# A change to a kernel

A Trainium2 kernel in raw Bass. Each change is traced through the code before it is run; then its result is given, and at the end why.

## The inputs

From the reference program:

~~~python
kernel_name = 'mk_xattn_seq_d4_seqx_r4_e2b37e'
~~~

The reference program's inputs, by name, type and shape:

~~~text
x: float32 [2, 1024, 256]
ctx_1024: float32 [2, 77, 256]
itok_BxS_0_255: int32 [2, 1024]
mask_Bx1x1xS2_if1: int32 [2, 1, 1, 77]
L0_xattn_w_qkv: float32 [256, 768]
L0_xattn_b_qkv: float32 [768]
L0_xattn_w_ckv: float32 [256, 512]
L0_xattn_b_ckv: float32 [512]
L0_xattn_g1: float32 [256]
L0_xattn_be1: float32 [256]
L0_xattn_g2: float32 [256]
L0_xattn_be2: float32 [256]
L0_xattn_gf: float32 [256]
L0_xattn_bf: float32 [256]
L0_xattn_w1: float32 [256, 1024]
L0_xattn_b1: float32 [1024]
L0_xattn_w2: float32 [1024, 256]
L0_xattn_b2: float32 [256]
L1_xattn_Wq: float32 [3, 256, 256]
L1_xattn_bq: float32 [3, 256]
L1_xattn_Wk: float32 [3, 256, 256]
L1_xattn_bk: float32 [3, 256]
L1_xattn_Wv: float32 [3, 256, 256]
L1_xattn_bv: float32 [3, 256]
L1_xattn_gamma: float32 [3, 256]
L1_xattn_beta: float32 [3, 256]
L1_xattn_Wff: float32 [3, 256, 256]
L1_xattn_bff: float32 [3, 256]
L2_xattn_gamma_q: float32 [256]
L2_xattn_gamma_kv: float32 [256]
L2_xattn_Wq: float32 [256, 256]
L2_xattn_Wk: float32 [256, 256]
L2_xattn_Wv: float32 [256, 256]
L2_xattn_Wo: float32 [256, 256]
L3_xattn_wv: float32 [16, 16]
L3_xattn_wk: float32 [16, 16]
L3_xattn_wq: float32 [16, 16]
L3_xattn_w_out: float32 [256, 256]
L3_xattn_b_out: float32 [256]
L3_xattn_g1: float32 [256]
L3_xattn_beta1: float32 [256]
L3_xattn_w_ff1: float32 [256, 1024]
L3_xattn_b_ff1: float32 [1024]
L3_xattn_w_ff2: float32 [1024, 256]
L3_xattn_b_ff2: float32 [256]
L3_xattn_g2: float32 [256]
L3_xattn_beta2: float32 [256]
~~~

## The kernel

This version passes the check below. Parts that the changes do not touch are left out, as marked.

~~~python
from contextlib import ExitStack
import concourse.bass as bass
from concourse import mybir
F32 = mybir.dt.float32
F32R = mybir.dt.float32r
BF16 = mybir.dt.bfloat16
I32 = mybir.dt.int32
ALU = mybir.AluOpType
ACT = mybir.ActivationFunctionType
AX = mybir.AxisListType
ds = bass.ds
B, T, D, F, SC = 2, 1024, 256, 1024, 77
P = 128
TOK = B * T
NT = TOK // P
TB = T // P
CH = 512
NC = TOK // CH
KT = D // P
ROWS_L0 = ["bv", "bcv", "b2", "g1", "be1", "g2", "be2", "gf", "bf"]
# ... lines 21 to 23 left out
COLS = {"L0q": 0, "L0k": 2, "L0c": 4, "L0f": 6, "L1q": 14, "L1k": 20, "L3f": 26}
# ... lines 25 to 29 left out
Q_RUNS = [(0, 3), (0, 2), (0, 1)]
K_RUNS = [(0, 3), (1, 3), (2, 3)]
K16 = 96
M_ROWS = 3
# ... lines 34 to 40 left out
        self.step, self.var_ready, self.std_ready, self.normed = s
# ... lines 42 to 50 left out
class KeyMaskSems:
    def __init__(self, s):
        self.row_ready, self.turned, self.row_cast, self.stored, self.spread = s
# ... lines 54 to 60 stand in the diff
         self.max_ready, self.max_split, self.cleared, self.sending) = s[0:11]
        self.loaded = s[11:18]
class FeatureItem:
    def __init__(self, mms, n, func, bias, src, dst):
        self.mms, self.n, self.func, self.bias, self.src, self.dst = mms, n, func, bias, src, dst
class ValueItem:
    def __init__(self, mms, p, row, g, dst):
        self.mms, self.p, self.row, self.g, self.dst = mms, p, row, g, dst
class KeyTile:
    def __init__(self, c, kind, j, diag, q0, first, last, index):
        self.c, self.kind, self.j, self.diag, self.q0 = c, kind, j, diag, q0
# ... lines 72 to 74 left out
        self.dh, self.n, self.ctx, self.self, self.causal = dh, n, ctx, self_keys, causal
        self.window, self.scale, self.masked, self.query_mask = window, scale, masked, query_mask
class MaxRows:
    def __init__(self, sems):
        self.total, self.sems = [0] * len(sems), sems
class Weights:
    def __init__(self, qkv=None, ckv=None, w1=None, w2=None, out=None, bd=None):
        self.qkv, self.ckv, self.w1, self.w2, self.out, self.bd = qkv, ckv, w1, w2, out, bd
# ... lines 83 to 85 left out
def program(nc, ctx, a, out):
    def sb(name, shape, dt=F32):
        return ctx.enter_context(nc.sbuf_tensor(name, shape, dt))
    def lasting(prefix, n):
        return [ctx.enter_context(nc.semaphore(f"{prefix}_{i}")) for i in range(n)]
    sets = [[ctx.enter_context(nc.semaphore(f"set{r}_{i}")) for i in range(SEMAPHORES)] for r in range(3)]
    taken = {}
    def sems(stage, kind, count):
        n = taken.get(stage, 0)
        taken[stage] = n + count
        assert taken[stage] <= SEMAPHORES
        return kind(sets[stage % 3][n:n + count])
# ... lines 98 to 100 left out
    Y = sb("y_tok", [P, NT * D])
    XT = sb("x_feat", [P, NT * D])
    WA = sb("w_even", [P, 6656])
    WB = sb("w_odd", [P, 4096])
    RA = sb("rows_even", [P, len(ROWS_L0), D])
    RB = sb("rows_odd", [P, len(ROWS_L1), D])
    STK = sb("stacks", [P, 2, 8192], F32R)
    VS = sb("v_group", [P, 2, 1152])
    OT = sb("o_feat", [P, CH])
    OD = sb("o_denom", [64, CH])
    SCR = sb("scratch", [P, CH])
    MB = sb("mask_rows", [P, TOK], BF16)
    COL = sb("cols", [P, NCOLS])
    CTXN = sb("ctx_tok", [P, B, D])
    CTXT = sb("ctx_feat", [P, KT, B * SC])
# ... lines 116 to 129 left out
    MP = sb("neg_max_parts", [32, 3, 3, P], BF16)
    MPR = sb("neg_max_parts_r", [16, 3, 2, P], F32R)
# ... lines 132 to 134 left out
    KB = sb("key_bias", [P, NT])
# ... lines 136 to 141 left out
    PS = ctx.enter_context(nc.psum_tensor("banks", [P, 8, CH], F32))
    X2 = X[:, :, :].rearrange("p t d -> p (t d)")
    Y3 = Y[:, :].rearrange("p (t d) -> p t d", d=D)
    XTF = XT[:, :].rearrange("p (k n) -> p k n", k=KT)
    PB = XT[:, :].rearrange("p (s r h n) -> p s r h n", s=2, r=2, h=2)
    Q3 = dram("q_parts", (B * 2, 3, 16, 8, T), BF16)
    K3 = dram("k_parts", (B * 2, 3, 16, 8, T), BF16)
    C3 = dram("kctx_parts", (B, 2, 3, 16, 8, SC), BF16)
    Q2 = dram("q_parts_r", (2, B * D, T), F32)
    K2 = dram("k_parts_r", (2, B * D, T), F32)
    C2 = dram("kctx_parts_r", (2, B * D, SC), F32)
    V16 = dram("v16", (B, 4, P, 9, 128), F32)
    V64 = dram("v64", (B, 2, P, 8, 128), F32)
# ... lines 155 to 157 left out
    def next_stage(e, who):
# ... lines 159 to 161 left out
        if who == "gpsimd":
            for sem in sets[(stages[who] - 1) % 3]:
                e.sem_clear(sem)
    def need(e, sem, value):
        if not (isinstance(value, int) and value <= 0):
            e.wait_ge(sem, value)
    def wview(W, off, k, n):
        return W[:, off:off + k * n].rearrange("p (k n) -> p k n", k=k)
    W0 = Weights(qkv=wview(WA, 0, KT, 768), ckv=wview(WA, 1536, KT, 512),
                         w1=wview(WA, 2560, KT, F), w2=wview(WA, 4608, F // P, D))
    W1 = [{n: wview(WB, (l % 2 * 4 + j) * 512, KT, D) for j, n in enumerate("qkvf")} for l in range(3)]
    W2 = {n: wview(WB, 2048 + j * 512, KT, D) for j, n in enumerate("qkvo")}
    W3 = Weights(w1=wview(WA, 0, KT, F), w2=wview(WA, 2048, F // P, D), out=wview(WA, 4096, KT, D),
                         bd=[WA[:, 4608 + 128 * j:4608 + 128 * (j + 1)] for j in range(5)])
    def row(R, names, name):
        return R[:, names.index(name), :]
# ... lines 178 to 194 left out
    def load_block2(e):
        for n in "qkvo":
            e.dma_start(W2[n], kp(a["W2" + n])).then_inc(ld.w2, 16)
    def load_block3(e):
        e.dma_start(RA[:, 0:8, :], a["rows23"].partition_broadcast(P)).then_inc(ld.w3, 16)
        for w, n in ((W3.w1, "w3_1"), (W3.w2, "w3_2"), (W3.out, "w3_out")):
            e.dma_start(w, kp(a[n])).then_inc(ld.w3, 16)
        e.wait_ge(ld.cleared, 1)
        for j, n in enumerate("qkv"):
            for h in range(8):
                e.dma_start(W3.bd[j][16 * h:16 * h + 16, 16 * h:16 * h + 16], a["w3" + n]).then_inc(ld.w3, 16)
# ... lines 206 to 233 left out
    def ln(stage):
        return sems(stage, NormSems, 4)
    def ln_vector(e, s, src, dst, g, b, mode, eps, nt=NT, p=P, per=4):
        n = 0
        for t in range(nt):
            e.bn_stats(STATS[0:p, t, :], src[0:p, t, :]).then_inc(s.step, 1)
        n += nt
        e.wait_ge(s.step, n)
        for t in range(nt):
            e.bn_aggr(MV[0:p, t, :], STATS[0:p, t, :]).then_inc(s.step, 1)
        n += nt
        e.wait_ge(s.step, n)
        mean, var = MV[0:p, 0:nt, 0], MV[0:p, 0:nt, 1]
        if mode == "rms":
            e.tensor_tensor(VE[0:p, 0:nt], mean, mean, ALU.mult).then_inc(s.step, 1)
            e.wait_ge(s.step, n + 1)
            e.scalar_tensor_tensor(VE[0:p, 0:nt], VE[0:p, 0:nt], eps, var, ALU.add, ALU.add).then_inc(s.var_ready, 1)
            n += 1
        elif mode == "unbiased":
            e.tensor_scalar(VE[0:p, 0:nt], var, D / (D - 1.0), None, ALU.mult).then_inc(s.var_ready, 1)
        else:
            e.tensor_scalar(VE[0:p, 0:nt], var, eps, None, ALU.add).then_inc(s.var_ready, 1)
        e.wait_ge(s.std_ready, 1)
        if mode == "unbiased":
            e.tensor_scalar(SD[0:p, 0:nt], SD[0:p, 0:nt], eps, None, ALU.add).then_inc(s.step, 1)
            n += 1
            e.wait_ge(s.step, n)
        e.reciprocal(RS[0:p, 0:nt], SD[0:p, 0:nt]).then_inc(s.step, 1)
        n += 1
        e.wait_ge(s.step, n)
        for c in range(nt // per):
            for t in range(per * c, per * c + per):
                if mode == "rms":
                    e.tensor_scalar(dst[0:p, t, :], src[0:p, t, :], RS[0:p, t:t + 1], None, ALU.mult).then_inc(s.step, 1)
                else:
                    e.tensor_scalar(dst[0:p, t, :], src[0:p, t, :], MV[0:p, t, 0:1], RS[0:p, t:t + 1],
                                    ALU.subtract, ALU.mult).then_inc(s.step, 1)
            n += per
            e.wait_ge(s.step, n)
# ... lines 273 to 276 left out
            else:
                e.tensor_tensor(d, d, gb, ALU.mult).then_inc(s.step, 1)
                n += 1
                e.wait_ge(s.step, n)
                e.tensor_tensor(d, d, b[0:p, :].unsqueeze(1).broadcast_to([p, per, D]), ALU.add).then_inc(s.normed, 1)
    def ln_scalar(e, s, nt=NT, p=P):
        e.wait_ge(s.var_ready, 1)
        e.activation(SD[0:p, 0:nt], VE[0:p, 0:nt], ACT.Sqrt).then_inc(s.std_ready, 1)
    def turn_tensor(e, s, src, ready=None, ctx_taken=None):
# ... lines 286 to 294 left out
    def turn_scalar(e, s):
        for c in range(NC):
            for k in range(KT):
                e.wait_ge(s.turned, 2 * c + k + 1)
                e.activation(XTF[:, k, c * CH:(c + 1) * CH], PS[:, 2 * c + k, :], ACT.Copy).then_inc(s.taken, 1)
    def tokens(src3):
        return lambda t, k: src3[:, t, k * P:(k + 1) * P]
    def turn_ctx_tensor(e, s, src, ready=None, value=1):
        if ready is not None:
            e.wait_ge(ready, value)
        for b in range(B):
            for k in range(KT):
                e.transpose(PS[:, 7, (k * B + b) * P:(k * B + b) * P + SC], src[0:SC, b, k * P:(k + 1) * P],
                            ID[0:SC, 0:SC]).then_inc(s.turned, 1)
    def turn_ctx_scalar(e, s):
        e.wait_ge(s.turned, B * KT)
        e.activation(CTXT[:, :, :].rearrange("p k (b n) -> p k b n", b=B),
# ... lines 312 to 338 stand in the diff
            ins.then_inc(s.step, 1)
            steps += 1
            e.wait_ge(s.step, steps)
# ... lines 342 to 354 stand in the diff
            else:
                r = v.row[0:v.p, :].rearrange("p (h w) -> p h w", h=hv)
                e.tensor_tensor(dst, src, r, ALU.add).then_inc(s.v_taken, 1)
# ... lines 358 to 398 stand in the diff
                else:
                    mms = [(w[:, k, off + m * P:off + (m + 1) * P], XTF[:, k, c * CH:(c + 1) * CH]) for k in range(KT)]
                its.append(FeatureItem(
                    mms=mms, n=CH, func=func, bias=0.0 if bias is None else COL[:, bias + m:bias + m + 1],
                    src=lambda x: x,
                    dst=lambda k, b=b, m=m, h=half: dst(k, b, m)[:, h * CH:(h + 1) * CH]))
        return its
    def c_items(w, off, dst, bias, func, diag=False):
        its = []
        for m in range(KT):
            if diag:
                mms = [(w, CTXT[:, m, :])]
            else:
                mms = [(w[:, k, off + m * P:off + (m + 1) * P], CTXT[:, k, :]) for k in range(KT)]
            its.append(FeatureItem(
                mms=mms, n=B * SC, func=func, bias=0.0 if bias is None else COL[:, bias + m:bias + m + 1],
                src=lambda x: x.rearrange("p (b n) -> p b n", b=B),
                dst=lambda k, m=m: dst(k, m)))
        return its
    q3_dst = lambda k, b, m: Q3[b * 2 + m, k].rearrange("d h n -> (d h) n")
    k3_dst = lambda k, b, m: K3[b * 2 + m, 2 - k].rearrange("d h n -> (d h) n")
    c3_dst = lambda k, m: C3[:, m, 2 - k].rearrange("b d h n -> (d h) b n")
# ... lines 421 to 430 stand in the diff
        return its
    def vc_items(w, off, rowv, dst, ngroup, diag=False):
        its = []
        for b in range(B):
            lhs = [CTXT[:, k, b * SC:(b + 1) * SC] for k in range(KT)]
            if diag:
                mms = [(slice(k * P, (k + 1) * P), [(lhs[k], w)]) for k in range(KT)]
            else:
                mms = [(slice(0, D), [(lhs[k], w[:, k, off:off + D]) for k in range(KT)])]
            its.append(ValueItem(mms=mms, p=SC, row=rowv, g=ngroup,
                                       dst=dst[b, :, 0:SC, 0, :].rearrange("g p w -> p g w")))
        return its
    m_rows = MaxRows(lasting("max_rows_slot", 3))
    def attention(stage, dh, groups, ctx_keys=False, self_keys=False, causal=False, window=False, scale=1.0,
                  masked=False, query_mask=False, constants_kept=False):
        A = Attention(dh=dh, n=groups, ctx=ctx_keys, self_keys=self_keys, causal=causal, window=window, scale=scale,
                            masked=masked, query_mask=query_mask)
        A.s = sems(stage, AttentionSems, 18)
        A.nh = 4 if dh == 16 else 2
        A.slots = (3 if self_keys else 7) if dh == 16 else (2 if self_keys else 3)
        A.turn = 3
        A.loop = self_keys and not masked
        A.ahead = 1 if self_keys else 2
        A.pairs = A.nh // 2
        A.tiles = []
        for c in range(2):
            n_self = 0 if not self_keys else 4 * (c + 1) if causal else TB
            keys = [("ctx", 0)] * ctx_keys + [("self", j) for j in range(n_self)]
            for i, (kind, j) in enumerate(keys):
                diag = causal and kind == "self" and j >= 4 * c
                A.tiles.append(KeyTile(c=c, kind=kind, j=j, diag=diag, q0=P * (j - 4 * c) if diag else 0,
                                               first=i == 0, last=i == len(keys) - 1, index=len(A.tiles)))
        A.nt = len(A.tiles)
        A.nt0 = sum(t.c == 0 for t in A.tiles)
        A.steps = A.nt * A.pairs
        A.chunks = []
# ... lines 467 to 472 left out
        A.outs = ("E",) if dh == 16 else ("D", "E")
        A.parts = 3 if dh == 16 else 2
        A.work = [order(A, r) for r in range(-1, A.n + 1)]
        A.rows_before = list(m_rows.total)
# ... lines 477 to 479 left out
        A.loads = q_loads + kv_loads * self_keys
        A.first_loads = (13 if dh == 16 else 4) * (not self_keys)
        A.constants_kept = constants_kept
        return A
    def order(A, r):
# ... lines 485 to 487 left out
        if r == -1:
            return [products(1) + m + (products(2) if A.ahead == 2 else [])]
        if r == A.n:
            return [[("C", -1, 1)] + [(w, -1, 1) for w in A.outs]]
        o = [[] for _ in range(A.nt + 1)]
        if r > 0:
            o[0].append(("C", -1, 1))
        if A.ahead == 2 and r + 1 < A.n:
            o[0] += m
# ... lines 497 to 503 stand in the diff
        o[min(A.nt0 + 1, A.nt)].insert(0, ("C", 0, 0))
        o[min(A.nt0 + 2, A.nt)] += [(w, 0, 0) for w in A.outs]
        if A.ahead == 1 and r + 1 < A.n:
            o[span] = m + o[span]
        return o
    def numbered(A, i, r):
        def count(k):
            return sum(x[0] != "C" for items in A.work[k + 1] for x in items)
# ... lines 512 to 515 left out
        for items in A.work[r + 1]:
            row = []
# ... lines 518 to 539 left out
    VS1 = VS[:, :, :].rearrange("p u n -> p (u n)")
    V_SLOTS = [VS[:, 0, :], VS[:, 1, :], WB[:, 2048:2048 + 1152]]
    def slot16(A, u):
        if A.self:
            at = u * (2048 + 2 * (P + T))
            q, k = STK1[:, at:at + 2048], STK1[:, at + 2048:at + 2048 + 2 * (P + T)]
        else:
            q, k = STK1[:, (u + 1) * 2048:(u + 2) * 2048], STK1[:, 0:2048]
        return q.bitcast(BF16).rearrange("p (h n) -> p h n", h=4), \
            k.bitcast(BF16).rearrange("p (h n) -> p h n", h=4 if A.self else 32)
    def slot64(A, u):
        if A.self:
            return [STK1[:, u * 8192 + 2048 * i:u * 8192 + 2048 * (i + 1)].rearrange("p (h n) -> p h n", h=2)
                    for i in range(4)]
        q = [STK1[:, u * 4096 + 2048 * i:u * 4096 + 2048 * (i + 1)] for i in range(2)]
        return [x.rearrange("p (h n) -> p h n", h=2) for x in q] + \
            [STK1[:, 12288 + 1024 * i:12288 + 1024 * (i + 1)].rearrange("p (h n) -> p h n", h=8) for i in range(2)]
    def head_of_k(A, g, h):
# ... lines 558 to 579 stand in the diff
        else:
# ... lines 581 to 618 stand in the diff
    def fill(e, where, value):
        e.memset(where, value)
        e.drain()
    def clear_slots(e, A):
        s = A.s
        if A.ctx:
            for u in range(A.slots if A.self else 1):
                fill(e, V_SLOTS[u][:, 0:P] if A.self else VS1[:, 0:A.n * P], 0.0)
        for u in range(0 if A.constants_kept else A.slots):
# ... lines 628 to 634 left out
            else:
                qa, qb, ka, kb = (x.bitcast(F32) for x in slot64(A, u))
# ... lines 637 to 643 left out
        e.drain().then_inc(s.cleared, 1)
    def attention_gpsimd(e, A):
# ... lines 646 to 648 left out
        def run(i, r):
# ... lines 650 to 656 left out
            for part in range(A.parts):
                if A.dh == 16:
                    dst, src = slot16(A, u)[0][K16 + part:K16 + part + 1], MP[0:32, k % 3, part, :]
                else:
                    dst, src = slot64(A, u)[1][64 + part:65 + part].bitcast(F32), MPR[0:16, k % 3, part, :].bitcast(F32)
                e.dma_start(dst.rearrange("o h (t n) -> o (h t) n", n=P), src).then_inc(m_rows.sems[k % 3], 16)
        each_step(A, e, run)
    def attention_tensor(e, A):
        s = A.s
        def chunk(w, dg, k, n, bank, i, r):
            need(e, s.chunk_free, n - 1)
            if w == "A":
# ... lines 669 to 671 left out
                kind, h, qt, half = A.chunks[k]
                q, keys = slot16(A, v) if A.dh == 16 else slot64(A, v)[0::2]
                rows = K16 if A.dh == 16 else P
# ... lines 675 to 686 left out
                else:
                    wide = min(CH, (qt + 1) * P - half * CH) if A.causal else CH
                    diag = A.causal and qt // 4 == half
                    k0 = half * CH + (P if A.dh == 16 else 0)
# ... lines 691 to 698 left out
            else:
                e.wait_ge(s.copied, (i * A.turn + (r + dg)) * 2 + (k + 1))
                rows = OT[:, :] if w == "E" else OD[:, :]
# ... lines 702 to 705 left out
        def scores(t, pair, i, r):
            st = t.index * A.pairs + pair
            need(e, s.gated if A.window else s.p_ready, (i * A.turn + r) * A.steps + (st - 1))
            for hh in range(2):
# ... lines 710 to 712 left out
                if A.dh == 16:
                    q, k = slot16(A, slot_of(A, r))
                    rows = K16 + M_ROWS * (not A.window)
                    k0 = 0 if t.kind == "ctx" else P + t.j * P
# ... lines 717 to 720 left out
                else:
                    qa, qb, ka, kb = slot64(A, slot_of(A, r))
# ... lines 723 to 795 left out
    def attention_vector(e, A):
# ... lines 797 to 878 left out
        def run(i, r):
            g = i * A.turn + r
            for idx, items in enumerate(numbered(A, i, r)):
# ... lines 882 to 884 left out
                for w, dg, k, n, bank in items:
                    if w == "C":
# ... lines 887 to 890 left out
                        e.tensor_copy(OT[:, :], PS[:, 4 + k if A.dh == 16 else 4, :]).then_inc(s.copied, 1)
# ... lines 892 to 925 left out
    def ffn_scalar(e, s, func, col):
        for i in range(NC * MT_F):
# ... lines 928 to 930 left out
            e.activation(HID[:, m, :], PS[:, i % 4, :], func, bias=COL[:, col + m:col + m + 1]).then_inc(s.hid_ready, 1)
# ... lines 932 to 951 left out
    def square_vector(e, s, bias=None, leaky=None):
        if bias is not None:
            add_row(e, bias)
        for j in range(NT // 2):
# ... lines 956 to 960 left out
            else:
                y = SCR[:, :].rearrange("p (t d) -> p t d", t=2)
                z = OT[:, :].rearrange("p (t d) -> p t d", t=2)
                e.tensor_tensor(y, o, leaky.unsqueeze(1).broadcast_to([P, 2, D]), ALU.add).then_inc(s.taken2, 1)
# ... lines 965 to 985 left out
    turn = lambda n: sems(n, TurnSems, 2)
    sq = lambda n: sems(n, SquareSems, 2)
    ff = lambda n: sems(n, FeedForwardSems, 4)
    mk = lambda n: sems(n, KeyMaskSems, 5)
    L = [6 + 5 * l for l in range(3)]
    at0 = attention(3, 16, 8, ctx_keys=True, self_keys=True, causal=True, scale=0.25)
    at1 = [attention(L[0] + 2, 64, 4, ctx_keys=True, scale=0.125, masked=True, query_mask=True)] + \
          [attention(L[l] + 2, 64, 4, self_keys=True, scale=0.125, masked=True, query_mask=True, constants_kept=l == 2)
           for l in (1, 2)]
    at2 = attention(23, 16, 8, ctx_keys=True, window=True, scale=0.25)
    at3 = attention(28, 16, 8, ctx_keys=True, scale=0.0625, masked=True)
    p0, p1, p2, p3 = project(2), [project(l + 1) for l in L], project(22), project(27)
# ... lines 998 to 1003 left out
    tn2, tn2c, tn2o = turn(21), turn(21), turn(24)
    tn3, tn3c, tn3o, tn3f = turn(26), turn(26), turn(29), turn(31)
# ... lines 1006 to 1024 stand in the diff
    @block.sync
    def _(e):
        nxt = lambda: next_stage(e, "sync")
# ... lines 1028 to 1035 stand in the diff
        nxt()
        nxt()
        load_block3(e)
        for l in range(3):
# ... lines 1040 to 1046 left out
            n = B if l == 0 else NT
# ... lines 1048 to 1050 left out
            e.dma_start(km.rearrange("(t p) -> t p", p=p), KZB[0:n, 0:p]).then_inc(m.stored, 16)
            e.wait_ge(m.stored, 16)
            e.dma_start(MB[:, 0:n * p], km.partition_broadcast(P)).then_inc(m.spread, 16)
# ... lines 1054 to 1061 stand in the diff
            nxt()
            nxt()
        e.dma_start(VS[:, :, :].rearrange("p u n -> p (u n)")[:, 0:TOK].bitcast(I32),
                    a["idx"].rearrange("b t -> (b t)").partition_broadcast(P)).then_inc(ld.masks, 16)
# ... lines 1066 to 1073 stand in the diff
        nxt()
        nxt()
# ... lines 1076 to 1083 stand in the diff
        nxt()
        nxt()
# ... lines 1086 to 1088 left out
        for c in range(NC):
            e.wait_ge(ln3o.normed, c + 1)
            e.dma_start(o[:, 4 * c:4 * c + 4, :], X[:, 4 * c:4 * c + 4, :]).then_inc(ld.out, 16)
        e.wait_ge(ld.out, 16 * NC)
    @block.gpsimd
    def _(e):
# ... lines 1095 to 1104 left out
        e.memset(WA[:, 4608:4992], 0.0).then_inc(ld.cleared, 1)
# ... lines 1106 to 1121 left out
        attention_gpsimd(e, at3)
# ... lines 1123 to 1125 left out
    def _(e):
        nxt = lambda: next_stage(e, "tensor")
        nxt()
# ... lines 1129 to 1135 stand in the diff
        turn_tensor(e, tn0f, tokens(Y3), ln0f.normed)
        nxt()
        ffn_tensor(e, ff0, W0.w1, W0.w2)
        nxt()
        for l in range(3):
            turn_tensor(e, tn1[l], tokens(X))
            n, p = (B, SC) if l == 0 else (NT, P)
            e.wait_ge(m1[l].row_ready, 1)
# ... lines 1144 to 1150 stand in the diff
            turn_tensor(e, tn1f[l], tokens(X), ln1[l].normed)
            nxt()
            square_tensor(e, sq1[l], W1[l]["f"])
            nxt()
# ... lines 1155 to 1161 stand in the diff
        turn_tensor(e, tn2o, tokens(Y3))
        nxt()
        square_tensor(e, sq2, W2["o"])
        nxt()
# ... lines 1166 to 1172 stand in the diff
        turn_tensor(e, tn3o, tokens(Y3))
        nxt()
        square_tensor(e, sq3, W3.out)
# ... lines 1176 to 1178 left out
        ffn_tensor(e, ff3, W3.w1, W3.w2)
        nxt()
    @block.scalar
    def _(e):
        nxt = lambda: next_stage(e, "scalar")
        nxt()
        turn_ctx_scalar(e, tn0c)
# ... lines 1186 to 1192 stand in the diff
        ln_scalar(e, ln02)
        ln_scalar(e, ln0f)
        turn_scalar(e, tn0f)
        nxt()
        ffn_scalar(e, ff0, ACT.Gelu, COLS["L0f"])
        nxt()
        for l in range(3):
            turn_scalar(e, tn1[l])
            n, p = (B, SC) if l == 0 else (NT, P)
# ... lines 1202 to 1208 stand in the diff
            ln_scalar(e, ln1[l])
            turn_scalar(e, tn1f[l])
            nxt()
            nxt()
        ln_scalar(e, ln2c, B, SC)
        turn_ctx_scalar(e, tn2c)
# ... lines 1215 to 1221 stand in the diff
        turn_scalar(e, tn2o)
        nxt()
        nxt()
# ... lines 1225 to 1231 stand in the diff
        turn_scalar(e, tn3o)
        nxt()
# ... lines 1234 to 1237 left out
        ffn_scalar(e, ff3, ACT.Relu, COLS["L3f"])
# ... lines 1239 to 1241 left out
    def _(e):
        nxt = lambda: next_stage(e, "vector")
# ... lines 1244 to 1250 stand in the diff
        add_attention(e)
        ln_vector(e, ln02, X, Y3, row(RA, ROWS_L0, "g2"), row(RA, ROWS_L0, "be2"), "layer", 1e-5)
        e.drain()
        ln_vector(e, ln0f, Y3, Y3, row(RA, ROWS_L0, "gf"), row(RA, ROWS_L0, "bf"), "layer", 1e-5)
        nxt()
        ffn_vector(e, ff0, row(RA, ROWS_L0, "b2"))
        nxt()
        for l in range(3):
# ... lines 1259 to 1265 stand in the diff
            add_attention(e)
            ln_vector(e, ln1[l], X, X, row(RB, ROWS_L1, f"gamma{l}"), row(RB, ROWS_L1, f"beta{l}"), "unbiased", 1e-8)
            nxt()
            square_vector(e, sq1[l], leaky=row(RB, ROWS_L1, f"bff{l}"))
# ... lines 1270 to 1274 left out
        for j in range(2):
            e.tensor_copy(W3.bd[3 + j].rearrange("p (d h) -> p d h", h=8), W3.bd[j].rearrange("p (h d) -> p d h", h=8))
        e.wait_ge(ld.masks, 16)
        ix = VS[:, :, :].rearrange("p u n -> p (u n)")[:, 0:TOK]
        e.tensor_scalar(ix, ix.bitcast(I32), POS[:, 0:1], None, ALU.subtract)
        e.drain()
        e.tensor_tensor(ix, ix, ix, ALU.mult)
# ... lines 1282 to 1288 stand in the diff
        nxt()
        square_vector(e, sq2)
        nxt()
# ... lines 1292 to 1298 stand in the diff
        nxt()
        square_vector(e, sq3, bias=r3("bout"))
# ... lines 1301 to 1341 left out
~~~

## The check

Each version is built for the chip and then run in the instruction-level simulator with its race detector on. The run must end, and the outputs must be finite and agree with the reference within bounds. A version can fail by a data race, a semaphore race, a deadlock, NaN or inf, wrong values, a read of memory that it has not written, or a refusal by the build. The simulator fills memory that was never written with NaN and refuses most reads of bytes that still belong to an earlier tile.

## Change 1, to the kernel above

~~~diff
--- before.py
+++ after.py
@@ -54,7 +54,7 @@
 class ProjectSems:
     def __init__(self, s):
         self.product, self.evacuated, self.split, self.step, self.v_product, self.v_taken, self.v_ready = s[0:7]
-        self.stored, self.v_stored = s[7:9], s[9:11]
+        self.stored, self.v_stored, self.first_part = s[7:11], s[11:13], s[13]
 class AttentionSems:
     def __init__(self, s):
         (self.s_ready, self.p_ready, self.gated, self.pv_tile, self.copied, self.chunk_ready, self.chunk_free,
@@ -312,27 +312,45 @@
                      PS[:, 7, :].rearrange("p (k b n) -> p k b n", k=KT, b=B)[:, :, :, 0:SC],
                      ACT.Copy).then_inc(s.taken, 1)
     RBUF = Y[:, 0:1024].rearrange("p (s n) -> p s n", s=2)
-    P3 = Y[:, 1024:2560].bitcast(BF16).rearrange("p (s k n) -> p s k n", s=2, k=3)
-    VT = Y[:, 2560:3584].rearrange("p (s n) -> p s n", s=2)
-    P2 = STK[:, 0, 0:2048].rearrange("p (s k n) -> p s k n", s=2, k=2)
-    def project_tensor(e, s, feat, vals):
-        for i, it in enumerate(feat):
-            need(e, s.evacuated, i - 3)
-            for j, (l, r) in enumerate(it.mms):
-                m = e.matmul(PS[0:P, i % 4, 0:it.n], l, r, start=(j == 0), stop=(j == len(it.mms) - 1))
-            m.then_inc(s.product, 1)
-        for i, v in enumerate(vals):
-            need(e, s.v_taken, i - 3)
-            for sl, mms in v.mms:
-                for j, (l, r) in enumerate(mms):
-                    m = e.matmul(PS[0:v.p, 4 + i % 4, sl], l, r, start=(j == 0), stop=(j == len(mms) - 1))
-            m.then_inc(s.v_product, 1)
-    def project_scalar(e, s, feat):
-        for i, it in enumerate(feat):
+    P3 = Y[:, 1024:4096].bitcast(BF16).rearrange("p (s k n) -> p s k n", s=4, k=3)
+    P2 = [x.rearrange("p (k n) -> p k n", k=2) for x in
+          [Y[:, 1024 * i:1024 * (i + 1)].bitcast(F32R) for i in (1, 2, 3)] + [STK[:, 1, 0:1024]]]
+    VT = [SCR[:, :], OT[:, :]]
+    def part(parts, i, k, n):
+        return P3[:, i % 4, k, 0:n] if parts == 3 else P2[i % 4][:, k, 0:n]
+    def in_order(sections):
+        nf = nv = 0
+        for feat, vals in sections:
+            for it in feat:
+                yield True, it, nf
+                nf += 1
+            for v in vals:
+                yield False, v, nv
+                nv += 1
+    def project_tensor(e, s, sections):
+        for is_feature, it, i in in_order(sections):
+            if is_feature:
+                need(e, s.split, i - 3)
+                for j, (l, r) in enumerate(it.mms):
+                    m = e.matmul(PS[0:P, i % 4, 0:it.n], l, r, start=(j == 0), stop=(j == len(it.mms) - 1))
+                m.then_inc(s.product, 1)
+            else:
+                need(e, s.v_taken, i - 3)
+                for sl, mms in it.mms:
+                    for j, (l, r) in enumerate(mms):
+                        m = e.matmul(PS[0:it.p, 4 + i % 4, sl], l, r, start=(j == 0), stop=(j == len(mms) - 1))
+                m.then_inc(s.v_product, 1)
+    def project_scalar(e, s, sections, parts):
+        for is_feature, it, i in in_order(sections):
+            if not is_feature:
+                continue
             e.wait_ge(s.product, i + 1)
             need(e, s.split, i - 1)
             e.activation(RBUF[:, i % 2, 0:it.n], PS[:, i % 4, 0:it.n], it.func, bias=it.bias).then_inc(s.evacuated, 1)
-    def project_vector(e, s, feat, vals, parts, relu):
+            if i >= 4:
+                e.wait_ge(s.stored[i % 4], 16 * parts * (i // 4))
+            e.activation(part(parts, i, 0, it.n), PS[:, i % 4, 0:it.n], it.func, bias=it.bias).then_inc(s.first_part, 1)
+    def project_vector(e, s, sections, parts, relu):
         steps = 0
         def step(ins):
             nonlocal steps
@@ -342,13 +360,13 @@
         vw = 32 if parts == 3 else 64
         hv = D // (16 if parts == 3 else 64)
         if parts == 3:
-            step(e.memset(VT[:, :, :], 1.0))
-        def value(i):
-            v = vals[i]
+            e.memset(VT[0], 1.0)
+            step(e.memset(VT[1], 1.0))
+        def value(v, i):
             e.wait_ge(s.v_product, i + 1)
             if i >= 2:
                 e.wait_ge(s.v_stored[i % 2], 16 * (i // 2))
-            dst = VT[0:v.p, i % 2, 0:hv * vw].rearrange("p (h w) -> p h w", w=vw)[:, :, 0:D // hv]
+            dst = VT[i % 2][0:v.p, 0:hv * vw].rearrange("p (h w) -> p h w", w=vw)[:, :, 0:D // hv]
             src = PS[0:v.p, 4 + i % 4, 0:D].rearrange("p (h w) -> p h w", h=hv)
             if v.row is None:
                 e.tensor_copy(dst, src).then_inc(s.v_taken, 1)
@@ -358,41 +376,57 @@
             if relu:
                 e.wait_ge(s.v_taken, i + 1)
                 e.tensor_scalar(dst, dst, 0.0, None, ALU.max).then_inc(s.v_ready, 1)
-        for i, it in enumerate(feat):
-            e.wait_ge(s.evacuated, i + 1)
-            if i >= 2:
-                e.wait_ge(s.stored[i % 2], 16 * parts * (i // 2))
+        for is_feature, it, i in in_order(sections):
+            if not is_feature:
+                value(it, i)
+                continue
+            e.wait_ge(s.first_part, i + 1)
             r = RBUF[:, i % 2, 0:it.n]
+            p1 = part(parts, i, 0, it.n)
             if parts == 3:
-                p1, p2, p3 = (P3[:, i % 2, k, 0:it.n] for k in range(3))
-                step(e.tensor_copy(p1, r))
+                p2, p3 = (part(parts, i, k, it.n) for k in (1, 2))
                 step(e.tensor_tensor(r, r, p1, ALU.subtract))
                 step(e.tensor_copy(p2, r))
                 e.tensor_tensor(p3, r, p2, ALU.subtract).then_inc(s.split, 1)
             else:
-                hi, lo = P2[:, i % 2, 0, 0:it.n], P2[:, i % 2, 1, 0:it.n]
-                step(e.tensor_copy(hi, r))
-                e.tensor_tensor(lo, r, hi.bitcast(F32), ALU.subtract).then_inc(s.split, 1)
-        for i in range(len(vals)):
-            value(i)
-    def project_sync(e, s, feat, vals, parts, relu):
-        for i, it in enumerate(feat):
-            e.wait_ge(s.split, i + 1)
-            for k in range(parts):
-                src = (P3 if parts == 3 else P2.bitcast(F32))[:, i % 2, k, 0:it.n]
-                e.dma_start(it.dst(k), it.src(src)).then_inc(s.stored[i % 2], 16)
-        for i, v in enumerate(vals):
-            e.wait_ge(s.v_ready if relu else s.v_taken, i + 1)
-            e.dma_start(v.dst, VT[0:v.p, i % 2, 0:v.g * 128].rearrange("p (g w) -> p g w", g=v.g)).then_inc(s.v_stored[i % 2], 16)
-        for u in range(2):
-            e.wait_ge(s.stored[u], 16 * parts * ((len(feat) + 1 - u) // 2))
-            e.wait_ge(s.v_stored[u], 16 * ((len(vals) + 1 - u) // 2))
+                e.tensor_tensor(part(parts, i, 1, it.n), r, p1.bitcast(F32), ALU.subtract).then_inc(s.split, 1)
+    def project_sync(e, s, sections, parts, relu, A):
+        feat0, val0 = (len(x) for x in sections[0])
+        n = [0, 0]
+        def wait_stores(feat, val):
+            for u in range(4):
+                need(e, s.stored[u], 16 * parts * ((feat + 3 - u) // 4))
+            for u in range(2):
+                need(e, s.v_stored[u], 16 * ((val + 1 - u) // 2))
+        lag = 2
+        piece = 0
+        for number, (is_feature, it, i) in enumerate(in_order(sections)):
+            if is_feature:
+                e.wait_ge(s.split, i + 1)
+                for k in range(parts):
+                    src = part(parts, i, k, it.n)
+                    src = src if parts == 3 else src.bitcast(F32)
+                    e.dma_start(it.dst(k), it.src(src)).then_inc(s.stored[i % 4], 16)
+            else:
+                e.wait_ge(s.v_ready if relu else s.v_taken, i + 1)
+                e.dma_start(it.dst, VT[i % 2][0:it.p, 0:it.g * 128].rearrange("p (g w) -> p g w", g=it.g))\
+                    .then_inc(s.v_stored[i % 2], 16)
+            n[not is_feature] += 1
+            if number == feat0 + val0 + lag - 1:
+                wait_stores(*n)
+                e.wait_ge(A.s.cleared, 1)
+            if number >= feat0 + val0 + lag - 1 and piece < LOAD_PIECES:
+                load_piece(e, A, piece)
+                piece += 1
+        for k in range(piece, LOAD_PIECES):
+            load_piece(e, A, k)
+        wait_stores(*n)
     def project(stage):
-        return sems(stage, ProjectSems, 11)
-    def q_items(w, off, dst, bias, func, diag=False):
+        return sems(stage, ProjectSems, 14)
+    def q_items(b, w, off, dst, bias, func, diag=False):
         its = []
-        for c in range(NC):
-            b, half = c // 2, c % 2
+        for half in range(T // CH):
+            c = b * (T // CH) + half
             for m in range(KT):
                 if diag:
                     mms = [(w, XTF[:, m, c * CH:(c + 1) * CH])]
@@ -421,10 +455,9 @@
     q2_dst = lambda k, b, m: Q2[k, b * D + m * P:b * D + (m + 1) * P, :]
     k2_dst = lambda k, b, m: K2[k, b * D + m * P:b * D + (m + 1) * P, :]
     c2_dst = lambda k, m: C2[k].rearrange("(b f) n -> f b n", b=B)[m * P:(m + 1) * P]
-    def v_items(w, off, rowv, dst, ngroup, tile0):
+    def v_items(b, w, off, rowv, dst, ngroup, tile0):
         its = []
-        for t in range(NT):
-            b = t // TB
+        for t in range(b * TB, (b + 1) * TB):
             mms = [(XTF[:, k, t * P:(t + 1) * P], w[:, k, off:off + D]) for k in range(KT)]
             its.append(ValueItem(mms=[(slice(0, D), mms)], p=P, row=rowv, g=ngroup,
                                        dst=dst[b, :, :, t % TB + tile0, :].rearrange("g p w -> p g w")))
@@ -497,7 +530,7 @@
         if r > 0:
             o[1] += [(w, -1, 1) for w in A.outs]
         start = 6 if A.self and A.dh == 64 else 0
-        span = A.nt - 2 if A.ahead == 1 else A.nt + 1
+        span = A.nt + 1 if A.ahead == 2 else A.nt - 4 if A.dh == 16 else A.nt - 2
         if r + A.ahead < A.n:
             for x in products(A.ahead):
                 o[start + x[2] * (span - start) // len(A.chunks)].append(x)
@@ -558,22 +591,23 @@
         return h if A.self else g * A.nh + h
     def slot_v(A, g, u):
         return V_SLOTS[u] if A.self else VS1[:, g * P:(g + 1) * P]
-    def load_group(e, A, g, u):
+    def load_group(e, A, g, u, pieces=(0, 1, 2, 3)):
         sem = A.s.loaded[u]
         if A.dh == 16:
             q, k = slot16(A, u)
             row = 0
-            for (q0, q1), (k0, k1) in zip(Q_RUNS, K_RUNS):
+            for piece, ((q0, q1), (k0, k1)) in enumerate(zip(Q_RUNS, K_RUNS)):
                 sl = slice(row, row + 16 * (q1 - q0))
                 row = sl.stop
+                if piece not in pieces:
+                    continue
                 def rows(parts, a, b):
-                    m = parts[g // 2, a:b, :, 4 * (g % 2):4 * (g % 2) + 4, :]
-                    return m.rearrange("k d h n -> (k d) h n")
+                    return parts[g // 2, a:b, :, 4 * (g % 2):4 * (g % 2) + 4, :].rearrange("k d h n -> (k d) h n")
                 e.dma_start(q[sl, :, :], rows(Q3, q0, q1)).then_inc(sem, 16)
                 if A.self:
                     e.dma_start(k[sl, :, P:P + T], rows(K3, k0, k1)).then_inc(sem, 16)
                     e.dma_start(k[sl, :, 0:SC], rows(C3.rearrange("b m k d h n -> (b m) k d h n"), k0, k1)).then_inc(sem, 16)
-            if A.self:
+            if A.self and 3 in pieces:
                 v = V16.rearrange("b g p t w -> (b g p) (t w)")
                 e.dma_start(V_SLOTS[u][:, 128:1152], v[g * P:(g + 1) * P, 128:1152]).then_inc(sem, 16)
                 e.dma_start(V_SLOTS[u][0:SC, 0:128], v[g * P:g * P + SC, 0:128]).then_inc(sem, 16)
@@ -581,38 +615,39 @@
             qa, qb, ka, kb = (x.bitcast(F32) for x in slot64(A, u))
             def rows(parts, part):
                 return parts[part, g * P:(g + 1) * P, :].rearrange("(h d) n -> d h n", h=2)
-            loads = [(qa[0:64], rows(Q2, 0)), (qa[64:P], rows(Q2, 1)), (qb[0:64], rows(Q2, 0))]
+            loads = [(0, qa[0:64], rows(Q2, 0)), (1, qa[64:P], rows(Q2, 1)), (2, qb[0:64], rows(Q2, 0))]
             if A.self:
-                loads += [(ka[0:64], rows(K2, 0)), (ka[64:P], rows(K2, 0)), (kb[0:64], rows(K2, 1)),
-                          (VS[:, u, 0:1024], V64.rearrange("b g p t w -> (b g) p (t w)")[g])]
-            for dst, src in loads:
-                e.dma_start(dst, src).then_inc(sem, 16)
-    def load_context(e, A):
+                loads += [(0, ka[0:64], rows(K2, 0)), (1, ka[64:P], rows(K2, 0)), (2, kb[0:64], rows(K2, 1)),
+                          (3, VS[:, u, 0:1024], V64.rearrange("b g p t w -> (b g) p (t w)")[g])]
+            for piece, dst, src in loads:
+                if piece in pieces:
+                    e.dma_start(dst, src).then_inc(sem, 16)
+    def load_context(e, A, piece):
         sem = A.s.loaded[0]
-        if A.dh == 16:
-            k, V = slot16(A, 0)[1], V16
-            loads = []
+        if piece == 3:
+            V = V16 if A.dh == 16 else V64
+            e.dma_start(VS1[0:SC, 0:A.n * P].rearrange("p (g w) -> p g w", g=A.n),
+                        V.rearrange("b g p t w -> p (b g) t w")[0:SC, :, 0, :]).then_inc(sem, 16)
+        elif A.dh == 16:
+            k = slot16(A, 0)[1]
+            row = sum(16 * (k1 - k0) for k0, k1 in K_RUNS[:piece])
+            k0, k1 = K_RUNS[piece]
             for m in range(B * 2):
-                row = 0
-                for k0, k1 in K_RUNS:
-                    src = C3[m // 2, m % 2, k0:k1].rearrange("k d h n -> (k d) h n")
-                    loads.append((k[row:row + 16 * (k1 - k0), 8 * m:8 * m + 8, 0:SC], src))
-                    row += 16 * (k1 - k0)
+                src = C3[m // 2, m % 2, k0:k1].rearrange("k d h n -> (k d) h n")
+                e.dma_start(k[row:row + 16 * (k1 - k0), 8 * m:8 * m + 8, 0:SC], src).then_inc(sem, 16)
         else:
-            (ka, kb), V = (x.bitcast(F32) for x in slot64(A, 0)[2:]), V64
-            part = [C2[i].rearrange("(h d) n -> d h n", d=64) for i in range(2)]
-            loads = [(ka[0:64, :, 0:SC], part[0]), (ka[64:P, :, 0:SC], part[0]), (kb[0:64, :, 0:SC], part[1])]
-        loads.append((VS1[0:SC, 0:A.n * P].rearrange("p (g w) -> p g w", g=A.n),
-                      V.rearrange("b g p t w -> p (b g) t w")[0:SC, :, 0, :]))
-        for dst, src in loads:
-            e.dma_start(dst, src).then_inc(sem, 16)
-    def first_loads(e, A):
-        e.wait_ge(A.s.cleared, 1)
+            ka, kb = (x.bitcast(F32) for x in slot64(A, 0)[2:])
+            dst, part = [(ka[0:64], 0), (ka[64:P], 0), (kb[0:64], 1)][piece]
+            e.dma_start(dst[:, :, 0:SC], C2[part].rearrange("(h d) n -> d h n", d=64)).then_inc(sem, 16)
+    LOAD_PIECES = 4
+    def load_piece(e, A, piece):
         if not A.self:
-            load_context(e, A)
-        load_group(e, A, 0, 0)
+            load_context(e, A, piece)
+        load_group(e, A, 0, 0, (piece,))
     def attention_sync(e, A):
         s = A.s
+        if A.self:
+            e.wait_ge(m_rows.sems[0], 16 * A.parts + A.rows_before[0])
         for g in range(1, A.n):
             need(e, s.pv_tile, (g - A.slots + 1) * A.nt)
             load_group(e, A, g, slot_of(A, g))
@@ -1006,19 +1041,25 @@
     sq1, sq2, sq3 = [sq(l + 4) for l in L], sq(25), sq(30)
     ff0, ff3 = ff(5), ff(32)
     ID_F, RELU = ACT.Identity, ACT.Relu
-    feat0 = q_items(W0.qkv, 0, q3_dst, COLS["L0q"], ID_F) + q_items(W0.qkv, D, k3_dst, COLS["L0k"], ID_F) + \
-        c_items(W0.ckv, 0, c3_dst, COLS["L0c"], ID_F)
-    val0 = v_items(W0.qkv, 2 * D, row(RA, ROWS_L0, "bv"), V16, 4, 1) + vc_items(W0.ckv, D, row(RA, ROWS_L0, "bcv"), V16, 4)
-    feat1, val1 = [], []
+    bv0, bcv0 = row(RA, ROWS_L0, "bv"), row(RA, ROWS_L0, "bcv")
+    sections0 = [(q_items(b, W0.qkv, 0, q3_dst, COLS["L0q"], ID_F) + q_items(b, W0.qkv, D, k3_dst, COLS["L0k"], ID_F),
+                  v_items(b, W0.qkv, 2 * D, bv0, V16, 4, 1)) for b in range(B)]
+    sections0[0] = (c_items(W0.ckv, 0, c3_dst, COLS["L0c"], ID_F) + sections0[0][0],
+                    vc_items(W0.ckv, D, bcv0, V16, 4) + sections0[0][1])
+    sections1 = []
     for l in range(3):
         w, bq, bk, bv = W1[l], COLS["L1q"] + 2 * l, COLS["L1k"] + 2 * l, row(RB, ROWS_L1, f"bv{l}")
-        feat1.append(q_items(w["q"], 0, q2_dst, bq, RELU) +
-                     (c_items(w["k"], 0, c2_dst, bk, RELU) if l == 0 else q_items(w["k"], 0, k2_dst, bk, RELU)))
-        val1.append(vc_items(w["v"], 0, bv, V64, 2) if l == 0 else v_items(w["v"], 0, bv, V64, 2, 0))
-    feat2 = q_items(W2["q"], 0, q3_dst, None, ID_F) + c_items(W2["k"], 0, c3_dst, None, ID_F)
-    val2 = vc_items(W2["v"], 0, None, V16, 4)
-    feat3 = q_items(W3.bd[3], 0, q3_dst, None, ID_F, diag=True) + c_items(W3.bd[4], 0, c3_dst, None, ID_F, diag=True)
-    val3 = vc_items(W3.bd[2], 0, None, V16, 4, diag=True)
+        q = [q_items(b, w["q"], 0, q2_dst, bq, RELU) for b in range(B)]
+        if l == 0:
+            sections1.append([(c_items(w["k"], 0, c2_dst, bk, RELU) + q[0], vc_items(w["v"], 0, bv, V64, 2)), (q[1], [])])
+        else:
+            sections1.append([(q[b] + q_items(b, w["k"], 0, k2_dst, bk, RELU), v_items(b, w["v"], 0, bv, V64, 2, 0))
+                              for b in range(B)])
+    q = [q_items(b, W2["q"], 0, q3_dst, None, ID_F) for b in range(B)]
+    sections2 = [(c_items(W2["k"], 0, c3_dst, None, ID_F) + q[0], vc_items(W2["v"], 0, None, V16, 4)), (q[1], [])]
+    q = [q_items(b, W3.bd[3], 0, q3_dst, None, ID_F, diag=True) for b in range(B)]
+    sections3 = [(c_items(W3.bd[4], 0, c3_dst, None, ID_F, diag=True) + q[0],
+                  vc_items(W3.bd[2], 0, None, V16, 4, diag=True)), (q[1], [])]
     r3 = lambda n: RA[:, ROWS_L3.index(n), :]
     r2 = lambda n: RA[:, 6 + ROWS_L2.index(n), :]
     block = ctx.enter_context(nc.Block())
@@ -1028,8 +1069,7 @@
         load_sync(e)
         nxt()
         nxt()
-        project_sync(e, p0, feat0, val0, 3, False)
-        first_loads(e, at0)
+        project_sync(e, p0, sections0, 3, False, at0)
         nxt()
         attention_sync(e, at0)
         nxt()
@@ -1054,8 +1094,7 @@
             e.wait_ge(m.spread, 16)
             e.wait_ge([ld.w1a, ld.w1b, ld.w1c][l], 64)
             nxt()
-            project_sync(e, p1[l], feat1[l], val1[l], 2, True)
-            first_loads(e, at1[l])
+            project_sync(e, p1[l], sections1[l], 2, True, at1[l])
             nxt()
             attention_sync(e, at1[l])
             nxt()
@@ -1066,8 +1105,7 @@
         e.wait_ge(ld.w2, 64)
         e.wait_ge(ld.w3, 16 * W3_LOADS)
         nxt()
-        project_sync(e, p2, feat2, val2, 3, False)
-        first_loads(e, at2)
+        project_sync(e, p2, sections2, 3, False, at2)
         nxt()
         attention_sync(e, at2)
         nxt()
@@ -1076,8 +1114,7 @@
         e.dma_start(CTXN[0:SC, :, :], a["ctx"].rearrange("b s d -> s b d")).then_inc(ld.ctx, 16)
         e.wait_ge(ld.ctx, 16)
         nxt()
-        project_sync(e, p3, feat3, val3, 3, False)
-        first_loads(e, at3)
+        project_sync(e, p3, sections3, 3, False, at3)
         nxt()
         attention_sync(e, at3)
         nxt()
@@ -1129,7 +1166,7 @@
         turn_ctx_tensor(e, tn0c, CTXN)
         turn_tensor(e, tn0, tokens(Y3), ln0.normed, tn0c.taken)
         nxt()
-        project_tensor(e, p0, feat0, val0)
+        project_tensor(e, p0, sections0)
         nxt()
         attention_tensor(e, at0)
         nxt()
@@ -1144,7 +1181,7 @@
             e.wait_ge(tn1[l].taken, 1)
             e.transpose(PS[0:n, 0, 0:p], KZ[0:p, 0:n], ID[0:p, 0:p]).then_inc(m1[l].turned, 1)
             nxt()
-            project_tensor(e, p1[l], feat1[l], val1[l])
+            project_tensor(e, p1[l], sections1[l])
             nxt()
             attention_tensor(e, at1[l])
             nxt()
@@ -1155,7 +1192,7 @@
         turn_ctx_tensor(e, tn2c, CTXN, ln2c.normed)
         turn_tensor(e, tn2, tokens(Y3), ln2.normed, tn2c.taken)
         nxt()
-        project_tensor(e, p2, feat2, val2)
+        project_tensor(e, p2, sections2)
         nxt()
         attention_tensor(e, at2)
         nxt()
@@ -1166,7 +1203,7 @@
         turn_ctx_tensor(e, tn3c, CTXN, ld.ctx, 16)
         turn_tensor(e, tn3, tokens(X), None, tn3c.taken)
         nxt()
-        project_tensor(e, p3, feat3, val3)
+        project_tensor(e, p3, sections3)
         nxt()
         attention_tensor(e, at3)
         nxt()
@@ -1186,7 +1223,7 @@
         ln_scalar(e, ln0)
         turn_scalar(e, tn0)
         nxt()
-        project_scalar(e, p0, feat0)
+        project_scalar(e, p0, sections0, 3)
         nxt()
         attention_scalar(e, at0)
         nxt()
@@ -1202,7 +1239,7 @@
             e.wait_ge(m1[l].turned, 1)
             e.activation(KZB[0:n, 0:p], PS[0:n, 0, 0:p], ACT.Copy, scale=NEG1 * 8).then_inc(m1[l].row_cast, 1)
             nxt()
-            project_scalar(e, p1[l], feat1[l])
+            project_scalar(e, p1[l], sections1[l], 2)
             nxt()
             attention_scalar(e, at1[l])
             nxt()
@@ -1215,7 +1252,7 @@
         ln_scalar(e, ln2)
         turn_scalar(e, tn2)
         nxt()
-        project_scalar(e, p2, feat2)
+        project_scalar(e, p2, sections2, 3)
         nxt()
         attention_scalar(e, at2)
         nxt()
@@ -1225,7 +1262,7 @@
         turn_ctx_scalar(e, tn3c)
         turn_scalar(e, tn3)
         nxt()
-        project_scalar(e, p3, feat3)
+        project_scalar(e, p3, sections3, 3)
         nxt()
         attention_scalar(e, at3)
         nxt()
@@ -1244,7 +1281,7 @@
         nxt()
         ln_vector(e, ln0, X, Y3, row(RA, ROWS_L0, "g1"), row(RA, ROWS_L0, "be1"), "layer", 1e-5)
         nxt()
-        project_vector(e, p0, feat0, val0, 3, False)
+        project_vector(e, p0, sections0, 3, False)
         nxt()
         attention_vector(e, at0)
         nxt()
@@ -1259,7 +1296,7 @@
             key_masks_vector(e, l)
             e.drain().then_inc(m1[l].row_ready, 1)
             nxt()
-            project_vector(e, p1[l], feat1[l], val1[l], 2, True)
+            project_vector(e, p1[l], sections1[l], 2, True)
             nxt()
             attention_vector(e, at1[l])
             nxt()
@@ -1282,7 +1319,7 @@
         e.drain()
         e.tensor_scalar(MB[:, :], ix, 1.0, None, ALU.is_le)
         nxt()
-        project_vector(e, p2, feat2, val2, 3, False)
+        project_vector(e, p2, sections2, 3, False)
         nxt()
         attention_vector(e, at2)
         nxt()
@@ -1292,7 +1329,7 @@
         e.tensor_scalar(MB[:, 0:B * SC], MI[:, 0:B * SC], 0.0, NEG3_ROUND, ALU.is_equal, ALU.mult)
         e.tensor_scalar(KB[0:SC, 0:B], MI[0:SC, B * SC:B * SC + B], 0.0, NEG3_ROUND / 16, ALU.is_equal, ALU.mult)
         nxt()
-        project_vector(e, p3, feat3, val3, 3, False)
+        project_vector(e, p3, sections3, 3, False)
         nxt()
         attention_vector(e, at3)
         nxt()
~~~

### Trace

1. The diff in order.
- `ProjectSems`: `stored` becomes four semaphores `s[7:11]`, `v_stored` is `s[11:13]`, new `first_part` is `s[13]`; `project` takes 14.
- Staging: `P3` gets four slots in `Y[:, 1024:4096]`; `P2` gets three slots in `Y` and one in `STK[:, 1, 0:1024]`; `VT` becomes `SCR`, `OT`.
- `project_tensor`, `_scalar`, `_vector`, `_sync` walk `in_order(sections)`; scalar now writes part 0; sync starts the next attention's loads early.
- `q_items`/`v_items` take a batch `b`; `sections0` to `sections3` replace the feature and value lists.
- `order`: `span` is `A.nt - 4` for the self, dh 16 case.
- `load_group`, `load_context` are cut into four pieces; `first_loads` goes; `attention_sync` gains a wait on `m_rows.sems[0]`.

2. Semaphore indices. `s[0:7]`, `s[7:11]`, `s[11:13]`, `s[13]` use 14 places, none shared. The set size is not printed, but `attention` takes 18 from one stage, and the printed lines give a project stage no other kind. No overflow of `SEMAPHORES` shows.

3. Sizes. `Y` is 16*256 = 4096 words. `RBUF` holds 0:1024. `P3` has 3072 words = 6144 bf16 = 4*3*512. `P2` slots 0 to 2 are words 1024:2048, 2048:3072, 3072:4096, each 2*512. `VT` slots are 512 wide; with 3 parts `hv * vw` is 16*32 = 512 and `it.g * 128` is 512; with 2 parts, 4*64 = 256. All fit.

4. Is `Y` live in a project stage? Layer 0 feeds `Y3` to the transposes of the preceding stage, and tensor starts matmuls after them. In the three middle layers `turn_tensor` reads `tokens(X)`. The old `RBUF` already overwrote token tiles 0 to 3 in every one of these stages, so a live whole `Y3` is excluded. A further alias of `Y[:, 3584:4096]` would stand in left-out lines.

5. `P2[3]` is flat `STK1` words 8192:9216. Self slot 0 of `slot64` covers 0:8192, so the early load of slot 0 misses it; slot 1's `qa` is 8192:10240. In the context form slot 0's q is 0:4096, k sits at 12288 and up, and word 8192 is slot 2's `qa`. Does it spoil constants kept for `l == 2`? `qa` is loaded whole by `qa[0:64]` and `qa[64:P]`, so it carries no constants; `qb` starts at 10240. Do the clears touch it? The old `P2` lay exactly on slot 0's `qa` beside the same clears, and the printed loop treats slots alike. Group 1 is loaded only after the last `wait_stores(*n)` on the same sync queue.

6. Feature pipeline. Tensor waits `need(e, s.split, i - 3)`: items 0 to 3 run free on banks 0 to 3; item 4 needs split 1. Split 1 follows vector's `wait_ge(s.first_part, 1)`, hence both activations reading bank 0. The removed `evacuated` wait is covered, though the bank is now read twice. `RBUF` has two slots: item 2 needs split 1, so vector has finished `r` of item 0. Part slots: item 4 on scalar waits `stored[0] >= 16*parts*1`; vector's parts 1 and 2 come after `first_part`, so after that wait. Item 17 of the 18 in `sections0` has slot 1, `i//4` = 4, and items 1, 5, 9, 13 make four: exact.

7. Vector waits only `first_part`, yet reads `r` written by the earlier activation on `evacuated`. Is that write complete? The Trainium skill, page "PSUM — Partial Sum Buffer", gives ScalarE and VectorE queues as strict FIFO, with engine-attached increments at completion. Both activations read the same source and stream the same count, the second issued behind the first. The same reading covers `e.memset(VT[0], 1.0)` before the counted memset of `VT[1]`. The engine order carries it; how the detector models it is not printed.

8. Legality. The activation writes bf16 or float32r to SBUF from PSUM; the subtraction reads `p1.bitcast(F32)`. Part 0 comes from the same function and bias as `r`, so residual parts still sum to the value. Both inputs of each subtraction start at partition 0.

9. Values. `v_taken i - 3` frees bank 4 + i%4; `v_stored[i % 2] >= 16*(i//2)` frees the tile. Index i is global over sections: batch 1's first value in `sections0` is i = 10, slot 0, wait 80, from stores 0, 2, 4, 6, 8: exact. Padding columns stay 1.0 because only `[:, :, 0:D // hv]` is written. `OT` and `SCR` are otherwise used in attention and square stages, separated by `nxt`.

10. Could interleaving deadlock? All engines use one order. Sync at its mid wait has already issued every store it counts; scalar's waits are on stores issued before. `cleared` was waited on by sync before `nxt` previously too. Tensor, scalar and vector do not wait on loads in this stage. No cycle closes.

11. Early loads. `sections0`: first section has 10 features and 2+8 values, so the trigger is number 21. `wait_stores(*n)` there counts 12 features: `stored[0..3]` each 3 items, 144; 10 values: 80 each. Those are the totals issued, so group 0 and all context are in DRAM. Group 0 reads `Q3[0]`, `K3[0]`, `V16` of b = 0, `C3`; later stores write `Q3[2]`, `Q3[3]`, `K3[2]`, `K3[3]`, `V16[1]`. For dh 64 group 0 reads rows 0:128, later stores rows 256 and up. The context-only case has 8 + 4 items: trigger 9, pieces at 9, 10, 11, the fourth after the loop. No overlap.

12. Counts of loads. Context dh 16: pieces 0 to 2 give 4 DMAs each, piece 3 one: 13, matching `A.first_loads`; dh 64 gives 3+1 = 4. Group dh 16 self: 9+2. dh 64 self: 3+4. `row` advances before `continue`, so partition slices stay right. `LOAD_PIECES` is bound before any call.

13. New wait: `16 * A.parts + A.rows_before[0]`. `attention_gpsimd` sends `A.parts` DMAs on `sems[k % 3]`, the whole row of one group, so this is group 0's maxima. They need group 0 only, already loaded, and work `r == -1` contains its products. Group 3's increments on that semaphore need a load behind this wait, so they cannot meet it early. The units of `rows_before` are in left-out lines 477 to 479.

14. `span`. For `at0`, nt = 5 + 9 = 14, span = 10. Products land at x[2]*10//n, at most 9; `m` goes first in `o[10]`, still after all products and below `A.nt`. `("C",0,0)` stays at 6, outputs at 7. Tensor and vector both derive their order from `A.work`, so numbering shifts together.

15. Forecast. No fault emerges. The riskiest access is the early load of group 0 beside running stores, closed by `wait_stores(*n)` and the batch split; next is `P2[3]` in `STK`, outside slot 0. Remaining doubt lies in hidden aliases of `SCR`, `OT` and `Y`, and in the same-engine ordering of step 7. A pass is expected.

Verdict before the run: it passes the check (chance of passing: 83 in 100).

### Result

The version passed the check.

## Why change 1 passed

A near version failed with a data race:

~~~text
RaceCondition: Single-core race (core 0)
WRITE(stacks) without proper synchronization with prior op READ(stacks) which is DVE instruction #813, but this WRITE is only synchronized with DVE instructions through #812. The current op is SDMA packets on HWDGE queue of SP (qSPDynamicHW) engines 0,1,2,3,4,5,6,7,8,9,10,11,12,13,14,15 (#228 on engine 0).
Prior Instruction I-13027 : DVE TensorTensor wait:S[set1_13]>=9 out=[dt.float32r@stacks_set+512:[[16384, 128], [1, 512]]] in=[dt.float32@y_tok_set:[[4096, 128], [1, 512]], dt.float32@stacks_set:[[16384, 128], [1, 512]]] op=AluOpType.subtract  update:S[set1_2]++1
[cut]
~~~

From that version to this one:

~~~diff
--- before.py
+++ after.py
@@ -314,8 +314,9 @@
     RBUF = Y[:, 0:1024].rearrange("p (s n) -> p s n", s=2)
     P3 = Y[:, 1024:4096].bitcast(BF16).rearrange("p (s k n) -> p s k n", s=4, k=3)
-    P2 = STK[:, :, 0:2048].rearrange("p a (s k n) -> p a s k n", s=2, k=2)
+    P2 = [x.rearrange("p (k n) -> p k n", k=2) for x in
+          [Y[:, 1024 * i:1024 * (i + 1)].bitcast(F32R) for i in (1, 2, 3)] + [STK[:, 1, 0:1024]]]
     VT = [SCR[:, :], OT[:, :]]
     def part(parts, i, k, n):
-        return P3[:, i % 4, k, 0:n] if parts == 3 else P2[:, i % 4 // 2, i % 2, k, 0:n]
+        return P3[:, i % 4, k, 0:n] if parts == 3 else P2[i % 4][:, k, 0:n]
     def in_order(sections):
         nf = nv = 0
~~~

The place most likely to break is the early load. `project_sync` now calls `load_piece` while features of the second section are still being split, and `load_group(e, A, 0, 0, ...)` writes `qa`, which in `slot64` starts at word 0 of `STK`.

The near version staged two-part features in `STK[:, :, 0:2048]`, so slot 0 took words 0:1024, inside `qa`. The message shows this. The DVE subtract reads `stacks` at 0, writes at 512 and waits `S[set1_13]>=9`, which is `first_part` for i = 8, slot 0.

`set1` fits stage 7, the layer with 6 features and 2 values in its first section. There loading starts at number 6+2+2-1 = 9, which is i = 7. Sync has then waited for split 8 only: DVE #812 is ordered, #813 is not. The message does not name the load; it is likely the `qa` DMA of piece 0.

The version that passed moves slots 0 to 2 into `Y` and slot 3 to `STK[:, 1, 0:1024]`, word 8192. Group 0 writes 0:8192 in the self form. In the context form it writes q in 0:4096, with keys from 12288. Neither reaches slot 3.

The deciding rule, from the message: a DMA write needs, on the engine that issues it, a wait that covers each other engine's last read of those bytes.

The trace in hindsight. Steps 3 and 5 decided it: slots 0 to 2 lie in `Y`, and "Self slot 0 of `slot64` covers 0:8192", so the load misses `P2[3]`; step 11's trigger numbers 21 and 9 recount correctly.

Step 4 is incomplete: in two-part stages `Y` words 1024:2560 are newly written too, not just 3584:4096.

Steps 2, 4, 5 (what the clears touch) and 13 (the units of `rows_before`) rest on left-out lines. The pass settles these doubts for the simulator. Step 7's reliance on FIFO order behind one counted increment was accepted by the race detector; on a chip it is not run.

To carry over. When loads for the next stage are moved up among the current stage's work, compare the SBUF words they write with every staging slot still used after the last wait before them, including slots reused by later items.
